# A change to a kernel

A Trainium2 kernel in Tile for eight cores. Each change is traced through the code before it is run; then its result is given, and at the end why.

## The inputs

From the reference program:

~~~python
kernel_name = 'mk_seq_postln_d1_jaxref_r8_890d24'
~~~

The reference program's inputs, by name, type and shape, before any split over the cores:

~~~text
L0_attn_hidden_states: bfloat16 [8, 256, 256]
L0_attn_Wq: bfloat16 [3072, 256]
L0_attn_Wkva: bfloat16 [128, 256]
L0_attn_kv_a_norm_weight: bfloat16 [64]
L0_attn_Wkvb: bfloat16 [4096, 64]
L0_attn_Wo: bfloat16 [256, 2048]
L0_attn_cos: bfloat16 [1, 64]
L0_attn_sin: bfloat16 [1, 64]
L0_ffn_w_gate: bfloat16 [1024, 256]
L0_ffn_w_up: bfloat16 [1024, 256]
L0_ffn_w_down: bfloat16 [256, 1024]
~~~

## The kernel

This version passes the check below.

~~~python
import contextlib
from concourse import mybir
from concourse.kernels.custom_comms.operand import DstId, remote_transfer
from concourse.libnrt import (
    PhysicalAddress,
    get_dma_mask_from_physical,
    logical_to_physical_core_id,
)
BF = mybir.dt.bfloat16
F32 = mybir.dt.float32
ALU = mybir.AluOpType
ACT = mybir.ActivationFunctionType
AX = mybir.AxisListType
SCALE = 192.0 ** -0.5
RMS_EPS = 1e-6
LN_EPS = 1e-5
P = 128
NEG = -1e30
GROUPS = [list(range(8))]
LAST = [range(1, 4), range(4, 8)]
ORDER = """
eq1:A m3:P6 s10:P7 x10:D em3:A m2:P1 em2:A s00:P0 e10b:A e10a:A q3:P6 m5:P1 x00:D m4:P2 eq3:D q2:P3 e00a:A
em4:A em5:D s11:P6 s13:P7 eq2:A m6:P1 x11:D x13:D e00b:A em6:A s01:P3 x01:D q4:P0 q5:P1 m7:P2 e11b:A p00a:P4
eq4:D p10a:P5 e11a:A p00b:P e13a:A e01b:A s12:P0 eq5:D ep00:D x12:D p10b:P s02:P1 e01a:A x02:D em7:A p01a:P4
p01b:P p11a:P2 e13b:A e12a:A e12b:A e02a:A ep01:D s14:P3 p11b:P ep10:D a00:P7 q7:P6 a01:P4 e02b:A q6:P5
r00:D s15:P0 eq7:A ep11:D x14:D r01:D p12a:P1 p02a:P6 p13a:P2 n00:D p12b:P x15:D p13b:P ep12:D t00:P7 n01:D
eq6:A s03:P5 e14b:A e14a:A x03:D e15b:A e15a:A N1:P3 eN1:A et00:D e03a:A p02b:P ep13:D s16:P4 e03b:A p14a:P0
p14b:P ep02:D p15a:P1 t01:P7 N2:P3 N3:P2 ep14:D a02:P6 p03a:P0 p03b:P eN2:A x16:D a11:P5 et01:A p15b:P r02:D
ep03:D s17:P3 n02:D eN3:A e16a:A a03:P0 N0:P7 ep15:D t02:P6 r03:D x17:D e16b:A a10:P2 p16a:P1 eN0:A n03:D
p16b:P r10:D et02:A a12:P4 r12:D r11:D o00:P7 t03:P0 o01:P e17a:A o02:P p17a:P6 e17b:A n10:D ep16:A et03:D
o03:P n11:D o04:P p17b:P t11:P1 n12:D ep17:A t10:P5 bna0:D a1h6:P4 et10:A aga0:D r1h6:D et11:A vea0:D pwa0:G
a1h7:P6 t12:P0 o10:P5 et12:A o11:P n1h6:D r1h7:D n1h7:D t1h6:P6 t1h7:P0 tsa0:D o12:P et1h6:D xt0:P7 et1h7:D
lt1:A o13:P o14:P ext0:D bna1:D y0i:P0 aga1:D vea1:D gu00:P7 pwa1:G si00:A gu01:P6 g00:D si01:A gu02:P1
tsa1:D si02:A gu03:P4 si03:A xt1:P5 g01:D d00:P d01:P g02:D ext1:A d02:P gu10:P5 g03:D d03:P gu12:P4 si10:A
bnb0:D agb0:D gu11:P1 si12:A si11:A gu13:P6 g10:D veb0:D g12:D pwb0:G g11:D y1i:P5 si13:A lt2:A d10:P
 d11:P g13:D d12:P d13:P bnb1:D agb1:D mine0:D sq:A rc:D mine1:D
"""
def root_route(arm):
    rank = arm.logical % 8
    root = logical_to_physical_core_id(arm.logical - rank, arm.node_id_4, trn_type="TRN2")
    return rank, root, get_dma_mask_from_physical(arm.pa.phys, root)
def root_arrivals(arm, ranks):
    root = logical_to_physical_core_id(arm.logical, arm.node_id_4, trn_type="TRN2")
    total = 0
    for r in ranks:
        peer = logical_to_physical_core_id(arm.logical + r, arm.node_id_4, trn_type="TRN2")
        total += bin(get_dma_mask_from_physical(peer, root)).count("1")
    return total
def input_shard_spec():
    return {"L0_attn_hidden_states": (("core_a", "core_b", "hbm"), None, None)}
def kernel(tc, ins, outs):
    nc = tc.nc
    out = outs[0]
    x = ins["L0_attn_hidden_states"]
    wq = ins["L0_attn_Wq"]
    wkva = ins["L0_attn_Wkva"]
    wnorm = ins["L0_attn_kv_a_norm_weight"]
    wkvb = ins["L0_attn_Wkvb"]
    wo = ins["L0_attn_Wo"]
    cos = ins["L0_attn_cos"]
    sin = ins["L0_attn_sin"]
    wg = ins["L0_ffn_w_gate"]
    wu = ins["L0_ffn_w_up"]
    wd = ins["L0_ffn_w_down"]
    with (
        tc.sbuf_pool(name="const", bufs=1) as cp,
    ):
        x2 = x.rearrange("b t d -> (b t) d")
        tiny = cp.tile([P, 1], F32, name="tiny")
        nc.vector.memset(tiny[:], 0.0)
        nc.scalar.activation(out=tiny[:], in_=tiny[:], func=ACT.Exp)
        wkva_n = cp.tile([P, 256], BF, name="wkva_n")
        nc.sync.dma_start(out=wkva_n[:], in_=wkva[:, :])
        xT = cp.tile([P, 2, 256], BF, name="xT")
        nc.scalar.dma_start_transpose(out=xT[:], in_=x2)
        csc = cp.tile([64, 2], BF, name="csc")
        nc.gpsimd.dma_start(out=csc[:, 0:1], in_=cos.rearrange("o d -> d o"))
        nc.gpsimd.dma_start(out=csc[:, 1:2], in_=sin.rearrange("o d -> d o"))
        ident = cp.tile([P, P], BF, name="ident")
        nc.gpsimd.memset(ident[:], 1.0)
        nc.gpsimd.affine_select(
            out=ident[:], in_=ident[:], pattern=[[1, P]], compare_op=ALU.is_equal,
            fill=0.0, base=0, channel_multiplier=-1)
        wn = cp.tile([P, 64], BF, name="wn")
        nc.gpsimd.dma_start(out=wn[:], in_=wnorm.rearrange("(o d) -> o d", o=1).to_broadcast([P, 64]))
        wkvb_r = wkvb.rearrange("(h t d) l -> d h t l", h=16, t=2)
        wq_r = wq.rearrange("(h e) c -> e h c", h=16)
        wk = [cp.tile([P, 8, 64], BF, name=f"wk{i}") for i in range(2)]
        wqn = [cp.tile([P, 4, 256], BF, name=f"wqn{i}") for i in range(4)]
        wqp = [cp.tile([P, 4, 256], BF, name=f"wqp{i}") for i in range(2)]
        wq_pp = wq.rearrange("(p t e) c -> t e p c", t=2, e=192)
        def load_pe(eng, i, lo, hi):
            if hi - lo == 1:
                eng.dma_start(out=wqp[i][:, lo, :], in_=wq_pp[:, P:192, 4 * i + lo, :])
            else:
                for t in range(2):
                    eng.dma_start(out=wqp[i][t * 64:(t + 1) * 64, lo:hi, :], in_=wq_pp[t, P:192, 4 * i + lo:4 * i + hi, :])
        nc.sync.dma_start(out=wk[0][:, 0:4, :], in_=wkvb_r[:, 0:4, 0, :])
        nc.sync.dma_start(out=wqn[0][:], in_=wq_r[0:P, 0:4, :])
        load_pe(nc.sync, 0, 0, 1)
        load_pe(nc.sync, 0, 1, 2)
        nc.scalar.dma_start(out=wk[0][:, 4:8, :], in_=wkvb_r[:, 4:8, 0, :])
        nc.scalar.dma_start(out=wqn[1][:], in_=wq_r[0:P, 4:8, :])
        load_pe(nc.sync, 0, 2, 4)
        nc.sync.dma_start(out=wk[1][:], in_=wkvb_r[:, 8:16, 0, :])
        load_pe(nc.sync, 1, 0, 4)
        for i in (2, 3):
            nc.sync.dma_start(out=wqn[i][:], in_=wq_r[0:P, i * 4:(i + 1) * 4, :])
        xn = cp.tile([P, 2, 256], BF, name="xn")
        nc.sync.dma_start(out=xn[:], in_=x2.rearrange("(b p) d -> p b d", p=P))
        wv = cp.tile([P, 16, 64], BF, name="wv")
        nc.sync.dma_start(out=wv[:], in_=wkvb_r[:, :, 1, :])
        woT = cp.tile([P, 16, 256], BF, name="woT")
        wgT = cp.tile([P, 2, 1024], BF, name="wgT")
        wuT = cp.tile([P, 2, 1024], BF, name="wuT")
        wdT = cp.tile([P, 8, 256], BF, name="wdT")
        nc.sync.dma_start_transpose(out=woT[:], in_=wo[:, :])
        nc.sync.dma_start_transpose(out=wgT[:], in_=wg[:, :])
        nc.sync.dma_start_transpose(out=wuT[:], in_=wu[:, :])
        nc.sync.dma_start_transpose(out=wdT[:], in_=wd[:, :])
        sh = cp.tile([64, 2, 32], BF, name="sh")
        nc.gpsimd.memset(sh[:, 0, :], 1.0)
        nc.gpsimd.memset(sh[:, 1, :], -1.0)
        nc.gpsimd.affine_select(
            out=sh[:, 0, :], in_=sh[:, 0, :], pattern=[[1, 32]],
            compare_op=ALU.is_equal, fill=0.0, base=32, channel_multiplier=-1)
        nc.gpsimd.affine_select(
            out=sh[:, 1, :], in_=sh[:, 1, :], pattern=[[1, 32]],
            compare_op=ALU.is_equal, fill=0.0, base=0, channel_multiplier=-1)
        nhalf = cp.tile([P, 2], F32, name="nhalf")
        nc.gpsimd.memset(nhalf[:], -0.5)
        eps_t = cp.tile([P, 1], F32, name="eps_t")
        nc.gpsimd.memset(eps_t[:], LN_EPS)
        kn = cp.tile([P, 2, 66], BF, name="kn")
        nc.gpsimd.memset(kn[:, :, 64:65], 1.0)
        cmask = cp.tile([P, 4, P], BF, name="cmask")
        nc.gpsimd.memset(cmask[:], 0.0)
        nc.gpsimd.affine_select(
            out=cmask[:], in_=cmask[:], pattern=[[0, 4], [-1, P]],
            compare_op=ALU.is_ge, fill=NEG, base=0, channel_multiplier=1)
        every = [cp.tile([P, 8, 256], BF, name=f"every{b}") for b in range(2)]
        AT = cp.tile([P, 8, 2, P], BF, name="AT")
        N = cp.tile([P, 8, 256], BF, name="N")
        qT = [cp.tile([P, 2, 256], BF, name=f"qT{p}") for p in range(8)]
        mine = [cp.tile([P, 256], BF, name=f"mine{b}") for b in range(2)]
        kT = cp.tile([P, 256], BF, name="kT")
        warm_in = cp.tile([P, 512], BF, name="warm_in")
        nc.vector.memset(warm_in[:], 0.0)
        with contextlib.ExitStack() as stack:
            stack.enter_context(tc.manual_schedule(engines={
                mybir.EngineType.PE, mybir.EngineType.Activation, mybir.EngineType.DVE, mybir.EngineType.Pool}))
            banks = [stack.enter_context(tc.psum_pool(name=f"bank{i}", bufs=1)) for i in range(8)]
            def psum(i, shape, dtype, name):
                return banks[i].tile(shape, dtype, tag=f"bank{i}", name=name)
            def sb(shape, dtype, name):
                return cp.tile(shape, dtype, name=name)
            def copy(eng, out, in_):
                (nc.scalar.copy if eng == "A" else nc.vector.tensor_copy)(out=out, in_=in_)
            def warm(tile_, n):
                for _ in range(n):
                    nc.tensor.matmul(tile_[:], lhsT=warm_in[:, 0:P], rhs=warm_in[:], start=True, stop=True)
            V = {}
            def pe_m(bank, p):
                m_ps = psum(bank, [P, 2, 2, 2, 64], F32, "m_ps")
                for c in range(2):
                    cl = slice(c * P, (c + 1) * P)
                    nc.tensor.matmul(m_ps[:, c, :, 0, :], lhsT=wqp[p // 4][:, p % 4, cl], rhs=ident[:], start=True, stop=True)
                    for t in range(2):
                        h = 2 * p + t
                        nc.tensor.matmul(m_ps[:, c, t, 1, :], lhsT=wqn[h // 4][:, h % 4, cl],
                                         rhs=wk[h // 8][:, h % 8, :], start=True, stop=True)
                V["m", p] = m_ps
            def ev_m(eng, p):
                M = V["M", p] = sb([P, 2, 2, P], BF, f"M{p}")
                copy(eng, M[:].rearrange("p a b c -> p (a b c)"), V["m", p][:].rearrange("p a b c d -> p (a b c d)"))
            def pe_q(bank, p):
                q_ps = V["q", p] = psum(bank, [P, 2, 256], F32, "q_ps")
                for t in range(2):
                    for c in range(2):
                        nc.tensor.matmul(q_ps[:, t, :], lhsT=V["M", p][:, c, t, :], rhs=xT[:, c, :],
                                         start=(c == 0), stop=(c == 1))
            def ev_q(eng, p):
                copy(eng, qT[p][:].rearrange("p a b -> p (a b)"), V["q", p][:].rearrange("p a b -> p (a b)"))
            def pe_s0(bank, g):
                s_ps = V["s0", g] = psum(bank, [P, 4, P], F32, "s0_ps")
                for t in range(4):
                    nc.tensor.matmul(s_ps[:, t, :], lhsT=qT[2 * g + t // 2][:, t % 2, 0:P], rhs=kT[:, 0:P],
                                     start=(t == 0), stop=False)
                nc.tensor.matmul(s_ps[:].rearrange("p a b -> p (a b)"), lhsT=ident[:],
                                 rhs=cmask[:].rearrange("p a b -> p (a b)"), start=False, stop=True)
            def pe_s1(bank, p):
                s_ps = V["s1", p] = psum(bank, [P, 2, 256], F32, "s1_ps")
                for t in range(2):
                    nc.tensor.matmul(s_ps[:, t, :], lhsT=qT[p][:, t, P:256], rhs=kT[:], start=(t == 0), stop=False)
                nc.tensor.matmul(s_ps[:, :, P:256], lhsT=ident[:], rhs=cmask[:, 0:2, :], start=False, stop=True)
            def dve_max(blk, i):
                n = 2 if blk else 4
                nmx = V["nmx", blk, i] = sb([P, n], F32, f"nmx{blk}_{i}")
                nc.vector.tensor_reduce(out=nmx[:], in_=V[f"s{blk}", i][:], axis=AX.X, op=ALU.max, negate=True)
                V["pr", blk, i] = sb([P, n, (blk + 1) * P], BF, f"pr{blk}_{i}")
            def act_exp(blk, i, half):
                n = 1 if blk else 2
                for t in range(half * n, half * n + n):
                    nc.scalar.activation(out=V["pr", blk, i][:, t, :], in_=V[f"s{blk}", i][:, t, :], func=ACT.Exp,
                                         bias=V["nmx", blk, i][:, t:t + 1])
            def pe_pt(bank, blk, i, half):
                if half == 0:
                    V["pt", blk, i] = psum(bank, [P, 4, P], BF, "pt_ps")
                pr = V["pr", blk, i][:].rearrange("p t k -> p (t k)")
                for k in (2 * half, 2 * half + 1):
                    nc.tensor.transpose(V["pt", blk, i][:, k, :], pr[:, k * P:(k + 1) * P], ident[:])
            def ev_pt(eng, blk, i):
                pT = V["pT", blk, i] = sb([P, 4, P], BF, f"pT{blk}_{i}")
                copy(eng, pT[:].rearrange("p a b -> p (a b)"), V["pt", blk, i][:].rearrange("p a b -> p (a b)"))
            def heads(tag):
                if tag[1] == "h":
                    return 1, int(tag[2]), 1
                return int(tag[0]), 2 * int(tag[1]), 2
            def pe_a(bank, tag):
                blk, p0, np_ = heads(tag)
                a_ps = V["a", tag] = psum(bank, [P, 2 * np_, 65], F32, "a_ps")
                for t in range(2 * np_):
                    if blk:
                        for j in range(2):
                            nc.tensor.matmul(a_ps[:, t, :], lhsT=V["pT", 1, p0 + t // 2][:, 2 * (t % 2) + j, :],
                                             rhs=kn[:, j, 0:65], start=(j == 0), stop=(j == 1))
                    else:
                        nc.tensor.matmul(a_ps[:, t, :], lhsT=V["pT", 0, p0 // 2][:, t, :], rhs=kn[:, 0, 0:65],
                                         start=True, stop=True)
            def dve_r(tag):
                r = V["r", tag] = sb([P, 2 * heads(tag)[2]], F32, f"r{tag}")
                nc.vector.reciprocal(out=r[:], in_=V["a", tag][:, :, 64])
            def dve_n(tag):
                n = 2 * heads(tag)[2]
                An = V["An", tag] = sb([P, n, 64], BF, f"An{tag}")
                nc.vector.tensor_tensor(out=An[:], in0=V["a", tag][:, :, 0:64],
                                        in1=V["r", tag][:].unsqueeze(2).to_broadcast([P, n, 64]), op=ALU.mult)
            def pe_t(bank, tag):
                n = heads(tag)[2]
                t_ps = V["t", tag] = psum(bank, [P, n, P], BF, "t_ps")
                for i in range(n):
                    nc.tensor.transpose(t_ps[:, i, :], V["An", tag][:, 2 * i:2 * i + 2, :].rearrange("p a b -> p (a b)"), ident[:])
            def ev_t(eng, tag):
                blk, p0, n = heads(tag)
                copy(eng, AT[:, p0:p0 + n, blk, :], V["t", tag][:])
            def pe_N(bank, i):
                n_ps = V["n", i] = psum(bank, [P, 2, 256], F32, "n_ps")
                for pp in range(2):
                    for t in range(2):
                        h = 4 * i + 2 * pp + t
                        nc.tensor.matmul(n_ps[t * 64:(t + 1) * 64, pp, :], lhsT=wv[:, h, :], rhs=woT[:, h, :],
                                         start=True, stop=True)
            def ev_N(eng, i):
                copy(eng, N[:, 2 * i:2 * i + 2, :].rearrange("p a b -> p (a b)"), V["n", i][:].rearrange("p a b -> p (a b)"))
            def pe_o(bank, b, k):
                if k == 0:
                    V["o", b] = psum(bank, [P, 256], F32, "o_ps")
                    nc.tensor.matmul(V["o", b][:], lhsT=ident[:], rhs=xn[:, b, :], start=True, stop=False)
                lo, hi = [(0, 2), (2, 4), (4, 6), (6, 7), (7, 8)][k]
                for p in range(lo, hi):
                    nc.tensor.matmul(V["o", b][:], lhsT=AT[:, p, b, :], rhs=N[:, p, :], start=False, stop=(p == 7))
            def ln_ps(w, b):
                return V["o" if w == "a" else "y", b][:]
            def dve_bn(w, b):
                st = V["st", w, b] = sb([P, 6], F32, f"st{w}{b}")
                nc.vector.bn_stats(out=st[:], in_=ln_ps(w, b))
            def dve_ag(w, b):
                mv = V["mv", w, b] = sb([P, 2], F32, f"mv{w}{b}")
                nc.vector.bn_aggr(out=mv[:], in_=V["st", w, b][:])
            def dve_ve(w, b):
                ve = V["ve", w, b] = sb([P, 1], F32, f"ve{w}{b}")
                nc.vector.tensor_scalar(out=ve[:], in0=V["mv", w, b][:, 1:2], scalar1=LN_EPS, scalar2=None, op0=ALU.add)
            def pool_pw(w, b):
                rstd = V["rstd", w, b] = sb([P, 1], F32, f"rstd{w}{b}")
                V["pw", w, b] = nc.gpsimd.tensor_tensor(out=rstd[:], in0=V["ve", w, b][:], in1=nhalf[:, 0:1], op=ALU.pow)
            def dve_scale(w, b, dst):
                nc.vector.tensor_scalar(out=dst[:], in0=ln_ps(w, b), scalar1=V["mv", w, b][:, 0:1],
                                        scalar2=V["rstd", w, b][:], op0=ALU.subtract, op1=ALU.mult)
            def dve_x1(b):
                V["x1", b] = sb([P, 256], BF, f"x1_{b}")
                dve_scale("a", b, V["x1", b])
            def act_sq():
                sd = V["sd"] = sb([P, 1], F32, "sd")
                nc.scalar.activation(out=sd[:], in_=V["mv", "b", 1][:, 1:2], func=ACT.Sqrt, bias=eps_t[:])
            def dve_rc():
                V["rstd", "b", 1] = sb([P, 1], F32, "rstdb1")
                nc.vector.reciprocal(out=V["rstd", "b", 1][:], in_=V["sd"][:])
            def act_load(func, name):
                nc.scalar.activation(out=sb([P, 1], F32, name)[:], in_=tiny[:], func=func)
            def pe_xt(bank, b):
                xt_ps = V["xt", b] = psum(bank, [P, 2, P], BF, "xt_ps")
                for c in range(2):
                    nc.tensor.transpose(xt_ps[:, c, :], V["x1", b][:, c * P:(c + 1) * P], ident[:])
            def ev_xt(eng, b):
                x1T = V["x1T", b] = sb([P, 2, P], BF, f"x1T{b}")
                copy(eng, x1T[:], V["xt", b][:])
                V["gT", b] = sb([P, 8, P], BF, f"gT{b}")
            def pe_y(bank, b):
                V["y", b] = psum(bank, [P, 256], F32, "y_ps")
                nc.tensor.matmul(V["y", b][:], lhsT=ident[:], rhs=V["x1", b][:], start=True, stop=False)
            def pe_gu(bank, b, k2):
                gu = V["gu", b, k2] = psum(bank, [P, 2, 2, P], F32, "gu")
                for i, w in enumerate((wgT, wuT)):
                    for kk in range(2):
                        k = 2 * k2 + kk
                        for c in range(2):
                            nc.tensor.matmul(gu[:, i, kk, :], lhsT=w[:, c, k * P:(k + 1) * P], rhs=V["x1T", b][:, c, :],
                                             start=(c == 0), stop=(c == 1))
            def act_silu(b, k2):
                th = V["th", b, k2] = sb([P, 2, P], F32, f"th{b}_{k2}")
                nc.scalar.activation(out=th[:], in_=V["gu", b, k2][:, 0, :, :], func=ACT.Silu)
            def dve_g(b, k2):
                nc.vector.tensor_tensor(out=V["gT", b][:, 2 * k2:2 * k2 + 2, :], in0=V["gu", b, k2][:, 1, :, :],
                                        in1=V["th", b, k2][:], op=ALU.mult)
            def pe_d(b, k2):
                for k in (2 * k2, 2 * k2 + 1):
                    nc.tensor.matmul(V["y", b][:], lhsT=V["gT", b][:, k, :], rhs=wdT[:, k, :], start=False, stop=(k == 7))
            warm_ps = psum(0, [P, 512], F32, "warm_ps")
            warm(warm_ps, 4)
            wT_ps = psum(1, [P, 2, P], BF, "wT_ps")
            for c in range(2):
                nc.tensor.transpose(wT_ps[:, c, :], wkva_n[:, c * P:(c + 1) * P], ident[:])
            wkvaT = sb([P, 2, P], BF, "wkvaT")
            nc.vector.tensor_copy(out=wkvaT[:], in_=wT_ps[:])
            csf = sb([64, 2], F32, "csf")
            nc.vector.tensor_copy(out=csf[:], in_=csc[:])
            rsin = sb([64, 64], BF, "rsin")
            nc.vector.tensor_scalar(out=rsin[:], in0=sh[:].rearrange("p a b -> p (a b)"), scalar1=csf[:, 1:2], scalar2=None, op0=ALU.mult)
            Rm = sb([64, 64], BF, "Rm")
            nc.vector.scalar_tensor_tensor(out=Rm[:], in0=ident[0:64, 0:64], scalar=csf[:, 0:1], in1=rsin[:],
                                           op0=ALU.mult, op1=ALU.add)
            warm(warm_ps, 2)
            ckv = psum(2, [P, 2, 64], F32, "ckv")
            for b in range(2):
                for c in range(2):
                    nc.tensor.matmul(ckv[:, b, :], lhsT=xT[:, c, b * P:(b + 1) * P], rhs=wkvaT[:, c, 0:64],
                                     start=(c == 0), stop=(c == 1))
            ss = sb([P, 2], F32, "ss")
            for b in range(2):
                nc.scalar.activation(out=sb([P, 64], F32, f"sqj{b}")[:], in_=ckv[:, b, :], func=ACT.Square, scale=0.125,
                                     accum_out=ss[:, b:b + 1])
            nc.vector.tensor_scalar(out=ss[:], in0=ss[:], scalar1=RMS_EPS, scalar2=None, op0=ALU.add)
            rs = sb([P, 2], F32, "rs")
            nc.gpsimd.tensor_tensor(out=rs[:], in0=ss[:], in1=nhalf[:], op=ALU.pow)
            for b in range(2):
                nc.gpsimd.memset(every[b][:], 0.0)
            pe_ps = psum(3, [64, 256], F32, "pe_ps")
            for c in range(2):
                nc.tensor.matmul(pe_ps[:], lhsT=wkvaT[:, c, 64:128], rhs=xT[:, c, :], start=(c == 0), stop=(c == 1))
            peT = sb([64, 256], BF, "peT")
            nc.scalar.copy(out=peT[:], in_=pe_ps[:])
            g_ps = psum(1, [64, 64], F32, "g_ps")
            nc.tensor.matmul(g_ps[:], lhsT=Rm[:], rhs=Rm[:], start=True, stop=True)
            G = sb([64, 64], BF, "G")
            nc.vector.tensor_copy(out=G[:], in_=g_ps[:])
            pe_m(4, 0)
            ev_m("A", 0)
            pe_m(5, 1)
            ev_m("A", 1)
            kT_ps = psum(7, [P, 2, P], F32, "kT_ps")
            nc.tensor.matmul(kT_ps[0:64, :, :].rearrange("p a b -> p (a b)"), lhsT=G[:], rhs=peT[:], start=True, stop=True)
            pe_q(6, 0)
            ev_q("A", 0)
            for b in range(2):
                nc.vector.scalar_tensor_tensor(out=kn[:, b, 0:64], in0=ckv[:, b, :], scalar=rs[:, b:b + 1],
                                               in1=wn[:], op0=ALU.mult, op1=ALU.mult)
            for b in range(2):
                nc.tensor.matmul(kT_ps[64:128, b, :], lhsT=kn[:, b, 0:64], rhs=ident[:], start=True, stop=True)
            nc.vector.tensor_scalar(out=kT[:], in0=kT_ps[:].rearrange("p a b -> p (a b)"), scalar1=SCALE, scalar2=None, op0=ALU.mult)
            pe_q(0, 1)
            LN = {"bn": dve_bn, "ag": dve_ag, "ve": dve_ve, "pw": pool_pw}
            ONE = {"lt1": lambda: act_load(ACT.Silu, "lt1"), "lt2": lambda: act_load(ACT.Sqrt, "lt2"), "sq": act_sq, "rc": dve_rc,
                   "mine0": lambda: dve_scale("b", 0, mine[0]), "mine1": lambda: dve_scale("b", 1, mine[1])}
            for token in ORDER.split():
                name, where = token.split(":")
                eng, bank = where[0], int(where[1:] or -1)
                d = [int(ch) for ch in name if ch.isdigit()]
                if name in ONE:
                    ONE[name]()
                elif name[:2] in LN and name[2] in "ab":
                    LN[name[:2]](name[2], d[0])
                elif name[:3] == "tsa":
                    dve_x1(d[0])
                elif name[:3] == "ext":
                    ev_xt(eng, d[0])
                elif name[:2] == "xt":
                    pe_xt(bank, d[0])
                elif name[:2] == "gu":
                    pe_gu(bank, *d)
                elif name[:2] == "si":
                    act_silu(*d)
                elif name[:2] == "em":
                    ev_m(eng, d[0])
                elif name[:2] == "eq":
                    ev_q(eng, d[0])
                elif name[:2] == "eN":
                    ev_N(eng, d[0])
                elif name[:2] == "ep":
                    ev_pt(eng, *d)
                elif name[:2] == "et":
                    ev_t(eng, name[2:])
                elif name[0] == "e":
                    act_exp(*d, "ab".index(name[-1]))
                elif name[0] == "m":
                    pe_m(bank, d[0])
                elif name[0] == "q":
                    pe_q(bank, d[0])
                elif name[0] == "s":
                    (pe_s1 if d[0] else pe_s0)(bank, d[1])
                elif name[0] == "x":
                    dve_max(*d)
                elif name[0] == "p":
                    pe_pt(bank, *d, "ab".index(name[-1]))
                elif name[0] == "a":
                    pe_a(bank, name[1:])
                elif name[0] == "r":
                    dve_r(name[1:])
                elif name[0] == "n":
                    dve_n(name[1:])
                elif name[0] == "t":
                    pe_t(bank, name[1:])
                elif name[0] == "N":
                    pe_N(bank, d[0])
                elif name[0] == "o":
                    pe_o(bank, *d)
                elif name[0] == "y":
                    pe_y(bank, d[0])
                elif name[0] == "g":
                    dve_g(*d)
                elif name[0] == "d":
                    pe_d(*d)
                else:
                    raise ValueError(token)
            pw = V["pw", "a", 1]
            tc.hold_ready_signals(GROUPS, pw.ins if hasattr(pw, "ins") else pw)
        with tc.collective(replica_groups=GROUPS, shared_outs=[every[0][:], every[1][:]], sems=3) as cc:
            for arm in tc.SwitchCoreId([mybir.EngineType.Pool], n=256):
                rank, root, mask = root_route(arm)
                if rank == 0:
                    cc.wait_entry_barrier(synchronizes=[every[0][:], every[1][:]])
                    cc.wait_inc(cc.sems[0], root_arrivals(arm, range(1, 8)), acquire=[every[0][:]])
                else:
                    pa = PhysicalAddress.from_phys(root)
                    for b in range(2):
                        cc.remote_dma_fused([remote_transfer(
                            dst_ids=[DstId(rid=pa.rid, pnc=pa.pnc)],
                            dma_engine_mask=mask,
                            remote_sem=cc.sems[0 if b == 0 else 1 if rank in LAST[0] else 2].sem,
                            src=mine[b][:],
                            dst=every[b][:, rank, :],
                        )])
            for i, ranks in enumerate(LAST):
                for arm in tc.SwitchCoreId([mybir.EngineType.Pool], n=256):
                    if arm.logical % 8 == 0:
                        cc.wait_inc(cc.sems[1 + i], root_arrivals(arm, ranks),
                                    acquire=[every[1][:, ranks[0]:ranks[-1] + 1, :]])
        rows = [out[:, b * P:(b + 1) * P, :].rearrange("r p d -> p r d") for b in range(2)]
        with tc.manual_schedule(engines={mybir.EngineType.SP}):
            for b in range(2):
                nc.sync.dma_start(out=rows[b][:, 0, :], in_=mine[b][:])
            nc.sync.dma_start(out=rows[0][:, 1:8, :], in_=every[0][:, 1:8, :])
            for ranks in LAST:
                nc.sync.dma_start(out=rows[1][:, ranks[0]:ranks[-1] + 1, :], in_=every[1][:, ranks[0]:ranks[-1] + 1, :])
~~~

## The check

Each version is built for the chip and then run in the instruction-level simulator with its race detector on. The run must end, and the outputs must be finite and agree with the reference within bounds. A version can fail by a data race, a semaphore race, a deadlock, NaN or inf, wrong values, a read of memory that it has not written, or a refusal by the build. The simulator fills memory that was never written with NaN and refuses most reads of bytes that still belong to an earlier tile. Tile gives a tile its slot at its first write; tiles of one tag take their slots in the order in which the code first writes them, while other ready work may be reordered; a deadlock over slots is found when the kernel is built. The race detector takes semaphore waits and drains, with what follows from them, as order. Queue order serves between TensorE's matmuls and transposes, except in the row-tile case below; on another engine it does not order a compute instruction's write after an earlier compute instruction's read, whatever the distance. It also counts as data races, when nothing orders them, two engines on one PSUM bank and 32-partition quadrant, reads included; two matmuls from different row tiles of one tiling mode into one bank and quadrant; and two Pool instructions in which different Q7 cores both read or both write the same 16 partitions, the cores being counted from each operand's start partition. A wait on an engine's compute instruction covers its earlier compute instructions. Most reads of SBUF or PSUM bytes last written under another tensor's name are refused, padding included.

## Change 1, to the kernel above

~~~diff
--- before.py
+++ after.py
@@ -19,21 +19,22 @@
 GROUPS = [list(range(8))]
 LAST = [range(1, 4), range(4, 8)]
 ORDER = """
-eq1:A m3:P6 s10:P7 x10:D em3:A m2:P1 em2:A s00:P0 e10b:A e10a:A q3:P6 m5:P1 x00:D m4:P2 eq3:D q2:P3 e00a:A
-em4:A em5:D s11:P6 s13:P7 eq2:A m6:P1 x11:D x13:D e00b:A em6:A s01:P3 x01:D q4:P0 q5:P1 m7:P2 e11b:A p00a:P4
-eq4:D p10a:P5 e11a:A p00b:P e13a:A e01b:A s12:P0 eq5:D ep00:D x12:D p10b:P s02:P1 e01a:A x02:D em7:A p01a:P4
-p01b:P p11a:P2 e13b:A e12a:A e12b:A e02a:A ep01:D s14:P3 p11b:P ep10:D a00:P7 q7:P6 a01:P4 e02b:A q6:P5
-r00:D s15:P0 eq7:A ep11:D x14:D r01:D p12a:P1 p02a:P6 p13a:P2 n00:D p12b:P x15:D p13b:P ep12:D t00:P7 n01:D
-eq6:A s03:P5 e14b:A e14a:A x03:D e15b:A e15a:A N1:P3 eN1:A et00:D e03a:A p02b:P ep13:D s16:P4 e03b:A p14a:P0
-p14b:P ep02:D p15a:P1 t01:P7 N2:P3 N3:P2 ep14:D a02:P6 p03a:P0 p03b:P eN2:A x16:D a11:P5 et01:A p15b:P r02:D
-ep03:D s17:P3 n02:D eN3:A e16a:A a03:P0 N0:P7 ep15:D t02:P6 r03:D x17:D e16b:A a10:P2 p16a:P1 eN0:A n03:D
-p16b:P r10:D et02:A a12:P4 r12:D r11:D o00:P7 t03:P0 o01:P e17a:A o02:P p17a:P6 e17b:A n10:D ep16:A et03:D
-o03:P n11:D o04:P p17b:P t11:P1 n12:D ep17:A t10:P5 bna0:D a1h6:P4 et10:A aga0:D r1h6:D et11:A vea0:D pwa0:G
-a1h7:P6 t12:P0 o10:P5 et12:A o11:P n1h6:D r1h7:D n1h7:D t1h6:P6 t1h7:P0 tsa0:D o12:P et1h6:D xt0:P7 et1h7:D
-lt1:A o13:P o14:P ext0:D bna1:D y0i:P0 aga1:D vea1:D gu00:P7 pwa1:G si00:A gu01:P6 g00:D si01:A gu02:P1
-tsa1:D si02:A gu03:P4 si03:A xt1:P5 g01:D d00:P d01:P g02:D ext1:A d02:P gu10:P5 g03:D d03:P gu12:P4 si10:A
-bnb0:D agb0:D gu11:P1 si12:A si11:A gu13:P6 g10:D veb0:D g12:D pwb0:G g11:D y1i:P5 si13:A lt2:A d10:P
- d11:P g13:D d12:P d13:P bnb1:D agb1:D mine0:D sq:A rc:D mine1:D
+ck:P0 csf:D sqB:A sqA:A rsn:D Rm:D ss:D pws:G w1:P m0:P1 pe:P2 em0:A gg:P3 m1:P4 epe:A q0:P1 knn:D eG:D
+kTp:P3 kTk:P em1:A q1:P4 ekT:D eq0:A eq1:A m3:P1 s10:P3 m2:P0 em3:A x10:D s00:P4 em2:A x00:D q3:P1 q2:P0
+e10a:A eq3:D p10a:P2 e10b:A m5:P3 e00b:A e00a:A em5:A eq2:D s11:P5 m6:P1 p00a:P4 x11:D p10b:P ep10:D s12:P0
+x12:D m4:P3 p00b:P em6:A ep00:D s01:P2 x01:D q5:P1 m7:P4 e11b:A em4:A e11a:A eq5:D e12b:A a00:P5 s13:P3
+em7:A r00:D e01a:A x13:D q4:P6 q7:P4 p11a:P1 e01b:A eq4:D e12a:A p11b:P s15:P7 p01a:P0 n00:D p01b:P e13a:A
+q6:P5 ep11:D e13b:A eq7:A s02:P3 p12a:P4 x15:D ep01:D eq6:A e15b:A p12b:P p13a:P0 s03:P5 x02:D e15a:A t00:P1
+a01:P7 ep12:D x03:D e02a:A e02b:A N1:P6 p13b:P p02a:P4 r01:D e03a:A et00:D N2:P2 n01:D p02b:P ep13:D s14:P1
+p15a:P7 ep02:D p03a:P3 N0:P0 e03b:A eN1:A p15b:P a02:P4 p03b:P eN2:A s16:P6 a10:P5 N3:P2 x14:D ep15:D r02:D
+eN0:A ep03:D e14a:A e14b:A a03:P0 o00:P3 x16:D r03:D t01:P7 s17:P1 n02:D n03:D eN3:A e16a:A t02:P4 et01:D
+p14a:P2 p14b:P e16b:A t03:P0 x17:D et02:A et03:A e17a:A a11:P7 o01:P o02:P r10:D r11:D ep14:D p16a:P4 o03:P
+p16b:P e17b:A ep16:A o04:P p17a:P2 n11:D a12:P7 p17b:P n10:D t10:P5 bna0:D ep17:A et10:A t11:P1 r12:D aga0:D
+n12:D a1h6:P4 a1h7:P2 r1h6:D et11:A vea0:D t12:P7 o10:P5 pwa0:G et12:A n1h6:D r1h7:D t1h6:P1 o11:P n1h7:D
+t1h7:P2 o12:P tsa0:D et1h6:D et1h7:D xt0:P3 o13:P o14:P ext0:D y0i:P2 gu00:P3 bna1:D aga1:D vea1:D lt1:A
+si00:A gu01:P1 si01:A pwa1:G gu02:P7 g00:D gu03:P4 si02:A tsa1:D g01:D g02:D si03:A xt1:P5 ext1:D d00:P
+d01:P g03:D d02:P gu10:P5 d03:P bnb0:D gu11:P4 si10:A gu12:P7 si11:A g10:D gu13:P5 agb0:D si12:A y1i:P1
+veb0:D si13:A g11:D lt2:A d10:P g12:D pwb0:G d11:P g13:D d12:P mine0:D d13:P bnb1:D agb1:D sq:A rc:D mine1:D
 """
 def root_route(arm):
     rank = arm.logical % 8
@@ -96,8 +97,9 @@
                 for t in range(2):
                     eng.dma_start(out=wqp[i][t * 64:(t + 1) * 64, lo:hi, :], in_=wq_pp[t, P:192, 4 * i + lo:4 * i + hi, :])
         nc.sync.dma_start(out=wk[0][:, 0:4, :], in_=wkvb_r[:, 0:4, 0, :])
-        nc.sync.dma_start(out=wqn[0][:], in_=wq_r[0:P, 0:4, :])
+        nc.sync.dma_start(out=wqn[0][:, 0:2, :], in_=wq_r[0:P, 0:2, :])
         load_pe(nc.sync, 0, 0, 1)
+        nc.sync.dma_start(out=wqn[0][:, 2:4, :], in_=wq_r[0:P, 2:4, :])
         load_pe(nc.sync, 0, 1, 2)
         nc.scalar.dma_start(out=wk[0][:, 4:8, :], in_=wkvb_r[:, 4:8, 0, :])
         nc.scalar.dma_start(out=wqn[1][:], in_=wq_r[0:P, 4:8, :])
@@ -322,61 +324,75 @@
                 nc.tensor.transpose(wT_ps[:, c, :], wkva_n[:, c * P:(c + 1) * P], ident[:])
             wkvaT = sb([P, 2, P], BF, "wkvaT")
             nc.vector.tensor_copy(out=wkvaT[:], in_=wT_ps[:])
+            warm(warm_ps, 1)
+            def pe_ck(bank):
+                ckv = V["ckv"] = psum(bank, [P, 2, 64], F32, "ckv")
+                for b in range(2):
+                    for c in range(2):
+                        nc.tensor.matmul(ckv[:, b, :], lhsT=xT[:, c, b * P:(b + 1) * P], rhs=wkvaT[:, c, 0:64],
+                                         start=(c == 0), stop=(c == 1))
+            ss = sb([P, 2], F32, "ss")
+            rs = sb([P, 2], F32, "rs")
             csf = sb([64, 2], F32, "csf")
-            nc.vector.tensor_copy(out=csf[:], in_=csc[:])
             rsin = sb([64, 64], BF, "rsin")
-            nc.vector.tensor_scalar(out=rsin[:], in0=sh[:].rearrange("p a b -> p (a b)"), scalar1=csf[:, 1:2], scalar2=None, op0=ALU.mult)
             Rm = sb([64, 64], BF, "Rm")
-            nc.vector.scalar_tensor_tensor(out=Rm[:], in0=ident[0:64, 0:64], scalar=csf[:, 0:1], in1=rsin[:],
-                                           op0=ALU.mult, op1=ALU.add)
-            warm(warm_ps, 2)
-            ckv = psum(2, [P, 2, 64], F32, "ckv")
-            for b in range(2):
+            G = sb([64, 64], BF, "G")
+            peT = sb([64, 256], BF, "peT")
+            def act_sq_ck(b):
+                nc.scalar.activation(out=sb([P, 64], F32, f"sqj{b}")[:], in_=V["ckv"][:, b, :], func=ACT.Square, scale=0.125,
+                                     accum_out=ss[:, b:b + 1])
+            def dve_ss():
+                nc.vector.tensor_scalar(out=ss[:], in0=ss[:], scalar1=RMS_EPS, scalar2=None, op0=ALU.add)
+            def pool_rs():
+                nc.gpsimd.tensor_tensor(out=rs[:], in0=ss[:], in1=nhalf[:], op=ALU.pow)
+                for b in range(2):
+                    nc.gpsimd.memset(every[b][:], 0.0)
+            def dve_kn():
+                for b in range(2):
+                    nc.vector.scalar_tensor_tensor(out=kn[:, b, 0:64], in0=V["ckv"][:, b, :], scalar=rs[:, b:b + 1],
+                                                   in1=wn[:], op0=ALU.mult, op1=ALU.mult)
+            def dve_csf():
+                nc.vector.tensor_copy(out=csf[:], in_=csc[:])
+            def dve_rsin():
+                nc.vector.tensor_scalar(out=rsin[:], in0=sh[:].rearrange("p a b -> p (a b)"), scalar1=csf[:, 1:2],
+                                        scalar2=None, op0=ALU.mult)
+            def dve_Rm():
+                nc.vector.scalar_tensor_tensor(out=Rm[:], in0=ident[0:64, 0:64], scalar=csf[:, 0:1], in1=rsin[:],
+                                               op0=ALU.mult, op1=ALU.add)
+            def pe_G(bank):
+                V["G"] = psum(bank, [64, 64], F32, "g_ps")
+                nc.tensor.matmul(V["G"][:], lhsT=Rm[:], rhs=Rm[:], start=True, stop=True)
+            def pe_pe(bank):
+                V["pe"] = psum(bank, [64, 256], F32, "pe_ps")
                 for c in range(2):
-                    nc.tensor.matmul(ckv[:, b, :], lhsT=xT[:, c, b * P:(b + 1) * P], rhs=wkvaT[:, c, 0:64],
-                                     start=(c == 0), stop=(c == 1))
-            ss = sb([P, 2], F32, "ss")
-            for b in range(2):
-                nc.scalar.activation(out=sb([P, 64], F32, f"sqj{b}")[:], in_=ckv[:, b, :], func=ACT.Square, scale=0.125,
-                                     accum_out=ss[:, b:b + 1])
-            nc.vector.tensor_scalar(out=ss[:], in0=ss[:], scalar1=RMS_EPS, scalar2=None, op0=ALU.add)
-            rs = sb([P, 2], F32, "rs")
-            nc.gpsimd.tensor_tensor(out=rs[:], in0=ss[:], in1=nhalf[:], op=ALU.pow)
-            for b in range(2):
-                nc.gpsimd.memset(every[b][:], 0.0)
-            pe_ps = psum(3, [64, 256], F32, "pe_ps")
-            for c in range(2):
-                nc.tensor.matmul(pe_ps[:], lhsT=wkvaT[:, c, 64:128], rhs=xT[:, c, :], start=(c == 0), stop=(c == 1))
-            peT = sb([64, 256], BF, "peT")
-            nc.scalar.copy(out=peT[:], in_=pe_ps[:])
-            g_ps = psum(1, [64, 64], F32, "g_ps")
-            nc.tensor.matmul(g_ps[:], lhsT=Rm[:], rhs=Rm[:], start=True, stop=True)
-            G = sb([64, 64], BF, "G")
-            nc.vector.tensor_copy(out=G[:], in_=g_ps[:])
-            pe_m(4, 0)
-            ev_m("A", 0)
-            pe_m(5, 1)
-            ev_m("A", 1)
-            kT_ps = psum(7, [P, 2, P], F32, "kT_ps")
-            nc.tensor.matmul(kT_ps[0:64, :, :].rearrange("p a b -> p (a b)"), lhsT=G[:], rhs=peT[:], start=True, stop=True)
-            pe_q(6, 0)
-            ev_q("A", 0)
-            for b in range(2):
-                nc.vector.scalar_tensor_tensor(out=kn[:, b, 0:64], in0=ckv[:, b, :], scalar=rs[:, b:b + 1],
-                                               in1=wn[:], op0=ALU.mult, op1=ALU.mult)
-            for b in range(2):
-                nc.tensor.matmul(kT_ps[64:128, b, :], lhsT=kn[:, b, 0:64], rhs=ident[:], start=True, stop=True)
-            nc.vector.tensor_scalar(out=kT[:], in0=kT_ps[:].rearrange("p a b -> p (a b)"), scalar1=SCALE, scalar2=None, op0=ALU.mult)
-            pe_q(0, 1)
+                    nc.tensor.matmul(V["pe"][:], lhsT=wkvaT[:, c, 64:128], rhs=xT[:, c, :], start=(c == 0), stop=(c == 1))
+            def pe_kt_pe(bank):
+                V["kT"] = psum(bank, [P, 2, P], F32, "kT_ps")
+                nc.tensor.matmul(V["kT"][0:64, :, :].rearrange("p a b -> p (a b)"), lhsT=G[:], rhs=peT[:], start=True, stop=True)
+            def pe_kt_lora():
+                for b in range(2):
+                    nc.tensor.matmul(V["kT"][64:128, b, :], lhsT=kn[:, b, 0:64], rhs=ident[:], start=True, stop=True)
+            def dve_kt():
+                nc.vector.tensor_scalar(out=kT[:], in0=V["kT"][:].rearrange("p a b -> p (a b)"), scalar1=SCALE, scalar2=None, op0=ALU.mult)
             LN = {"bn": dve_bn, "ag": dve_ag, "ve": dve_ve, "pw": pool_pw}
-            ONE = {"lt1": lambda: act_load(ACT.Silu, "lt1"), "lt2": lambda: act_load(ACT.Sqrt, "lt2"), "sq": act_sq, "rc": dve_rc,
+            ONE = {"sqA": lambda: act_sq_ck(0), "sqB": lambda: act_sq_ck(1), "ss": dve_ss, "pws": pool_rs, "csf": dve_csf,
+                   "rsn": dve_rsin, "Rm": dve_Rm, "knn": dve_kn, "kTk": pe_kt_lora, "ekT": dve_kt,
+                   "w1": lambda: warm(warm_ps, 1),
+                   "lt1": lambda: act_load(ACT.Silu, "lt1"), "lt2": lambda: act_load(ACT.Sqrt, "lt2"), "sq": act_sq, "rc": dve_rc,
                    "mine0": lambda: dve_scale("b", 0, mine[0]), "mine1": lambda: dve_scale("b", 1, mine[1])}
+            OPEN = {"ck": pe_ck, "gg": pe_G, "pe": pe_pe, "kTp": pe_kt_pe}
             for token in ORDER.split():
                 name, where = token.split(":")
                 eng, bank = where[0], int(where[1:] or -1)
                 d = [int(ch) for ch in name if ch.isdigit()]
                 if name in ONE:
                     ONE[name]()
+                elif name in OPEN:
+                    OPEN[name](bank)
+                elif name == "eG":
+                    copy(eng, G[:], V["G"][:])
+                elif name == "epe":
+                    copy(eng, peT[:], V["pe"][:])
                 elif name[:2] in LN and name[2] in "ab":
                     LN[name[:2]](name[2], d[0])
                 elif name[:3] == "tsa":
~~~

### Trace

1. Inventory of the diff, in order.
   - `ORDER` is rewritten. It now begins with the prologue tokens `ck:P0 csf:D sqB:A sqA:A rsn:D Rm:D ss:D pws:G w1:P m0:P1 pe:P2`, and most bank numbers change.
   - The load of `wqn[0]` is split into head slices 0:2 and 2:4 on the sync queue.
   - The inline prologue becomes closures: `pe_ck`, `act_sq_ck`, `dve_ss`, `pool_rs`, `dve_kn`, `dve_csf`, `dve_rsin`, `dve_Rm`, `pe_G`, `pe_pe`, `pe_kt_pe`, `pe_kt_lora`, `dve_kt`. One `warm(warm_ps, 1)` is issued before the token loop, and a second one becomes token `w1`.
   - `ONE` gains entries, and `OPEN` and two branches (`eG`, `epe`) are added to the dispatcher.
   - Collective, output DMAs and semaphores are untouched.

2. The `wqn[0]` split. Does every slice still get written? The first DMA writes `wqn[0][:, 0:2, :]` from `wq_r[0:P, 0:2, :]`, the second `[:, 2:4, :]` from heads 2:4. Together they cover the four heads of `[P, 4, 256]`. `pe_m` for p=0 reads h=0,1 and for p=1 reads h=2,3. The shapes match on both sides, so this is complete.

3. Dispatcher. Do new names fall into an old branch?
   - `ck`, `gg`, `pe` and `kTp` are caught by `name in OPEN`, before `name[0] == "p"` or `"g"`.
   - `eG` and `epe` are caught by equality before `name[:2] == "ep"`.
   - `sqB`, `ss`, `rsn`, `Rm`, `pws`, `knn`, `kTk`, `ekT`, `csf` and `w1` are keys of `ONE`.
   - `int(where[1:] or -1)` gives 0 for `P0` and -1 for `w1:P`, whose lambda ignores the bank. Each token reaches its function.

4. Prologue data flow.
   - `ck` sets `V["ckv"]`; `sqB` and `sqA` then write `ss[:, 1:2]` and `ss[:, 0:1]`; `ss` updates both columns; `pws` writes `rs`; `knn` reads `rs`.
   - `csf`, `rsn`, `Rm`, `gg`, `eG` stand in that order, and `kTp` follows both `epe` and `eG`.
   - `kTk` follows `knn`; `ekT` follows `kTk`.
   - Every new read has its writer earlier in the code, under the same name.
   - The operands keep their engines: Pool touches only `ss`, `nhalf`, `rs` and `every`, all in SBUF.

5. Bank 0, by hand. The pools are `tc.psum_pool(name=f"bank{i}", bufs=1)`, and `psum` uses `tag=f"bank{i}"`, so bank 0 has one slot.
   - `warm_ps = psum(0, [P, 512], F32, "warm_ps")` gets the slot at its first write, in `warm(warm_ps, 4)`.
   - `warm(warm_ps, 1)` is a fifth matmul into the same tile.
   - Token `ck:P0` calls `psum(0, [P, 2, 64], F32, "ckv")`. Its first matmul is the first write of a second tile of tag `bank0`, so it needs the slot of `warm_ps` to be free.
   - Eight tokens later, `w1:P` runs `warm(warm_ps, 1)`, a sixth access to `warm_ps`.

   When is `warm_ps` released? A tile's release depends on all its accessors, so it depends on the `w1` matmul as well.

6. Could `w1` go ahead of `ck`, so that the release comes first? Both are TensorE matmuls. The code is under `tc.manual_schedule(engines={mybir.EngineType.PE, ...})`, which pins TensorE to the written order, and there `ck` precedes `w1`. The internals of `manual_schedule` are not printed, but its use with a hand-written interleaving in `ORDER` leaves only that meaning. The Trainium skill states that TensorE's matmuls start and complete in program order, its reorder window pulling forward only weight loads; the hardware therefore cannot lift `w1` over `ck` either. The chain is: `ck` waits for the release of `warm_ps`, the release waits for `w1`, and `w1` stands behind `ck` on TensorE. That is a cycle.

7. Was this cycle in the old text? There `warm(warm_ps, 2)` preceded `ckv = psum(2, ...)`, which was in bank 2. The next tile of bank 0 was `pe_q(0, 1)`, after every warm matmul. The old order released `warm_ps` before it was needed. The new one moves `ckv` into bank 0 and also pushes one warm matmul past it, and the combination closes the loop.

8. Could the result instead be an overlapping write, with `w1` clobbering `ckv`? That would need the slot to be handed over while an accessor of `warm_ps` is still pending. Since the release counts every accessor, the allocator has no free slot to hand to `ckv`, so the stall comes first.

9. Other banks, briefly.
   - Bank 1: `wT_ps` is read by the `wkvaT` copy before `m0`; `em0` precedes `q0`; `eq0` precedes `m3`.
   - Bank 3: `gg` is read by `eG` before `kTp`; `ekT` precedes `s10`; `m5:P3` follows `e10b`.
   - Bank 4: `em1` precedes `q1`, and `eq1` precedes `s00`.
   - Bank 2: `epe` precedes `p10a`.
   - Bank 0 after `ck`: `knn` precedes `m2`, and `em2` precedes `q2`.

   No second late access like `w1` shows in these; the later part of `ORDER` was not walked bank by bank.

10. Weighing. The prologue's data dependencies and the new DMA slices hold. The `bank0` cycle between `warm_ps` and `ckv` does not depend on timing or on the core, and it is met while instructions are being scheduled, before any simulated run. The forecast is a slot deadlock found when the kernel is built.

Verdict before the run: it deadlocks (chance of passing: 4 in 100).

### Result

The version deadlocked.

~~~text
concourse.bass_interp.DeadlockException: Deadlock detected!
Tile ckv_223 (needed by I-224, InstMatmult from kernel.py::332) is waiting for a slot of tag 'bank0' of pool 'bank0' (bufs=1); all of that tag's slots are held by warm_ps_205.
If the tiles on a line above must be live at the same time, raise bufs= for their tag or give some of them another tag.
Core 0, ins I-225, InstMatmult from kernel.py::332 deadlocked waiting for instruction I-224, InstMatmult from kernel.py::332 to start in instruction I-225
Core 0, ins I-226, InstMatmult from kernel.py::332 deadlocked waiting for instruction I-225, InstMatmult from kernel.py::332 to start in instruction I-226
Core 0, ins I-230, InstActivation from kernel.py::342 deadlocked waiting for instruction I-225, InstMatmult from kernel.py::332 to complete in instruction I-230
Core 0, ins I-230, InstActivation from kernel.py::342 deadlocked waiting for instruction I-227, InstMatmult from kernel.py::332 to complete in instruction I-230
Core 0, ins I-232, InstActivation from kernel.py::342 deadlocked waiting for instruction I-230, InstActivation from kernel.py::342 to start in instruction I-232
Core 0, ins I-235, InstTensorScalarPtr from kernel.py::345 deadlocked waiting for instruction I-230, InstActivation from kernel.py::342 to complete in instruction I-235
Core 0, ins I-235, InstTensorScalarPtr from kernel.py::345 deadlocked waiting for instruction I-232, InstActivation f
~~~

## Trying a fix

Steps 5 and 6 found it: `ckv_223`, needed by I-224, waits for the one slot of `bank0`, held by `warm_ps_205`, whose last use is `w1:P` behind `ck:P0`. A repair must separate them; bank 5 is unused until `s11:P5`, after `knn`. The printed message is cut.

~~~diff
--- before.py
+++ after.py
@@ -20,5 +20,5 @@
 LAST = [range(1, 4), range(4, 8)]
 ORDER = """
-ck:P0 csf:D sqB:A sqA:A rsn:D Rm:D ss:D pws:G w1:P m0:P1 pe:P2 em0:A gg:P3 m1:P4 epe:A q0:P1 knn:D eG:D
+ck:P5 csf:D sqB:A sqA:A rsn:D Rm:D ss:D pws:G w1:P m0:P1 pe:P2 em0:A gg:P3 m1:P4 epe:A q0:P1 knn:D eG:D
 kTp:P3 kTk:P em1:A q1:P4 ekT:D eq0:A eq1:A m3:P1 s10:P3 m2:P0 em3:A x10:D s00:P4 em2:A x00:D q3:P1 q2:P0
 e10a:A eq3:D p10a:P2 e10b:A m5:P3 e00b:A e00a:A em5:A eq2:D s11:P5 m6:P1 p00a:P4 x11:D p10b:P ep10:D s12:P0
~~~

With `ck:P5`, `ckv` takes an empty bank and `warm_ps` keeps bank 0 until `w1`, before `m2:P0`. `knn`, the last read of `ckv`, precedes `s11:P5`. A walk of all eight banks through `ORDER` finds every tile's last reader ahead of the next tile's first write, and every operand's writer ahead of its reader. The remaining risk is a race or refusal that the build stop hid. Chance of passing: 93 in 100.

The patched version passed the check.

The run confirms that `ckv` in bank 5 breaks the cycle and that the rest of `ORDER` builds and passes; the patched version was not run on a chip. The patch cures the fault and keeps the late `w1` warm matmul, giving up only bank 0 for `ckv`. It adds no real order: `s11:P5` reads `kT`, which already depends on `knn`. Putting `w1:P` ahead of `ck:P0` is another place to mend.

## Why change 1 failed

A one-slot tag passes to its next tile only when every accessor of the present one is done, and a write-only warm-up matmul counts. That comes from `bufs=1`, the shared tag and Tile's release after all accessors; `manual_schedule` listing PE appears to keep the written order. Before the change, `ckv` in bank 2 and all warm matmuls ahead of `pe_q(0, 1)` protected these lines.

On a chip. The build stops while the instructions are being ordered, so no program exists and nothing reaches a chip.

The trace in hindsight. The forecast was right, and steps 5 and 6 decide it. Step 6 rests on `manual_schedule`, whose internals are not printed; the message's I-225 waiting for I-224 to start fits the pinned order. The first result settles step 8's question: the allocator stalled instead of handing the slot over. Step 9 left the later part of `ORDER` unwalked, and the first build stopped at `ckv`; the patched version, with that part unchanged, passed, so it hid no second fault that the check finds.

To carry over. When a manually ordered kernel moves a tile into a one-slot tag, such as a PSUM bank here, list every access to the tile that held the slot before, write-only warm-up matmuls included. Check that each access on the engine of the new tile's first write stands ahead of that write, and that no access on another engine has to wait for it, directly or through other instructions.
